# A change to a kernel

A Trainium2 kernel in raw Bass. Each change is traced through the code before it is run; then its result is given, and at the end why.

## The inputs

From the reference program:

~~~python
kernel_name = 'mk_prb_d1_jaxref_r8_2d1c0c'
~~~

The reference program's inputs, by name, type and shape:

~~~text
L0_attn_x: float32 [32, 256, 128]
L0_attn_wq: float32 [16, 128, 8]
L0_attn_bq: float32 [16, 1, 8]
L0_attn_wk: float32 [16, 128, 8]
L0_attn_bk: float32 [16, 1, 8]
L0_attn_wv: float32 [16, 128, 8]
L0_attn_bv: float32 [16, 1, 8]
L0_attn_wo: float32 [128, 128]
L0_attn_bo: float32 [128]
L0_ffn_W_r: float32 [128, 128]
L0_ffn_W_k: float32 [128, 128]
L0_ffn_W_v: float32 [128, 128]
L0_ffn_mu_r: float32 [128]
L0_ffn_mu_k: float32 [128]
~~~

## The kernel

This version passes the check below. Parts that the changes do not touch are left out, as marked.

~~~python
from contextlib import ExitStack
import concourse.bass as bass
from concourse import mybir
F32 = mybir.dt.float32
BF16 = mybir.dt.bfloat16
ALU = mybir.AluOpType
ACT = mybir.ActivationFunctionType
AX_X = mybir.AxisListType.X
P = 128
B, S, D = 32, 256, 128
H = 16
E = D // H
ST = S // P
# ... lines 14 to 16 left out
NG = H // G
SW = 32
VW = SW // 2
MW = VW + E + 1
# ... lines 21 to 23 left out
KS = TERMS * E
RG = P // 2
KE = KS + 3
Q_SLOTS = {"h": (0, 3, 1), "m": (3, 6, 2), "l": (4, 5, 1)}
K_SLOTS = {"h": (2, 5, 1), "m": (0, 6, 5), "l": (1, 2, 1)}
SPILLS = 5
HALF = H // 2
# ... lines 31 to 37 stand in the diff
WARM = 9
MAX_BANK = (0, 1, 2, 0, 1, 2, 0, 1, 0, 2, 1, 0, 2, 1, 0, 2)
def before_in_bank(v):
    return next(i for i in (*range(v - 1, -1, -1), *range(H - 1, v, -1)) if MAX_BANK[i] == MAX_BANK[v])
def rows_of(u):
    return u // HALF, (u % HALF) // 2, u % 2
def split_attention_ffn_kernel(nc, x, weights, columns, bo, out):
# ... lines 45 to 47 left out
    with ExitStack() as ctx:
# ... lines 49 to 52 left out
        def sem(name):
            return ctx.enter_context(nc.semaphore(name))
        w = sb("w", [P, 7, D])
        col = sb("col", [P, 5])
        bo_all = sb("bo_all", [P, D])
        ident = sb("ident", [P, P])
        ident16 = sb("ident16", [P, P], BF16)
        x_in = [sb(f"x_in{i}", [P, ST, D]) for i in range(TURN)]
        stats = sb("stats", [P, ST, 6])
        moments = sb("moments", [P, ST, 2])
# ... lines 63 to 67 left out
        xn = sb("xn", [P, ST, D])
        xn_t = [sb(f"xn_t{i}", [P, 1 + S]) for i in range(TURN)]
# ... lines 70 to 80 left out
        val = [sb(f"val{i}", [P, ST, H // 2, 3, VW]) for i in range(2)]
        mixed = sb("mixed", [P, 2, S])
        inv_den = sb("inv_den", [P, ST * H])
        att = sb("att", [P, ST * H, E])
        att_t = sb("att_t", [P, S])
        dx = sb("dx", [P, S])
        mixed_x = [sb(f"mixed_x{i}", [P, 2, S]) for i in range(2)]
        gate = sb("gate", [P, ST * D])
        act_r = sb("act_r", [P, S])
        act_sq = sb("act_sq", [P, S])
        ffn = sb("ffn", [P, ST * D])
        x_bo = [sb(f"x_bo{i}", [P, ST, D]) for i in range(TURN)]
        rest = [sb(f"rest{i}", [P, ST * D]) for i in range(2)]
        projected = sb("projected", [P, ST * D])
# ... lines 95 to 98 left out
        misc = [psum(f"misc{i}", [P, 2 * S]) for i in range(2)]
        def shift_in_bank(bank):
            return bank[0:2 * 3 * PR, 0:S // 2].bitcast(BF16)
        weights_in = sem("weights_in")
        ident_zero, ident_made, consts_made = sem("ident_zero"), sem("ident_made"), sem("consts_made")
        k_filled = [sem(f"k_filled{i}") for i in range(2)]
        val_made = sem("val_made")
        x_in_done = [sem(f"x_in_done{i}") for i in range(TURN)]
        stats_done, moments_done, var_done, rstd_done = (sem("stats_done"), sem("moments_done"), sem("var_done"),
                                                         sem("rstd_done"))
        tables_in = sem("tables_in")
        xn_done, xn_t_psum, xn_t_done = sem("xn_done"), sem("xn_t_psum"), sem("xn_t_done")
        qk_psum = [sem(f"{a}_psum") for a in "qk"]
        h_done = [sem(f"{a}_h_done") for a in "qk"]
        qk_rest_done = [sem(f"{a}_rest_done") for a in "qk"]
        m_done, l_done = sem("m_done"), sem("l_done")
        spill_done = sem("spill_done")
        ops_in = [sem(f"ops_in{i}") for i in range(2)]
        max_scores = [sem(f"max_scores{u}") for u in range(H)]
        max_done = [sem(f"max_done{u}") for u in range(H)]
        max_h = [sem(f"max_h{i}") for i in range(2)]
        max_rest1 = [sem(f"max_rest1_{i}") for i in range(2)]
        max_m = [sem(f"max_m{i}") for i in range(2)]
        max_split = [sem(f"max_split{i}") for i in range(2)]
        shift_psum = [sem(f"shift_psum{i}") for i in range(2)]
        shift_done = [sem(f"shift_done{i}") for i in range(2)]
        shift_in = [sem(f"shift_in{i}") for i in range(2)]
        exp_scores = [sem(f"exp_scores{u}") for u in range(H)]
        exp_done = [sem(f"exp_done{u}") for u in range(H)]
        val_psum, val_done = sem("val_psum"), sem("val_done")
        mix_psum = [sem(f"mix_psum{g}") for g in range(NG)]
        mixed_done, tokens_psum = sem("mixed_done"), sem("tokens_psum")
# ... lines 131 to 136 stand in the diff
        act_sq_done, ffn_psum, ffn_done = sem("act_sq_done"), sem("ffn_psum"), sem("ffn_done")
        x_bo_done, rest_done, y_done = sem("x_bo_done"), sem("rest_done"), sem("y_done")
        out_done = [sem(f"out_done{i}") for i in range(2)]
        N_WEIGHT_DMAS = 3
        def after(eng, semaphore, count):
            if not isinstance(count, int) or count > 0:
                eng.wait_ge(semaphore, count)
        def steps(eng, step, transfers=()):
            def straight(t):
                def n(d):
                    return min(t + d + 1, B)
                step(t, t % TURN, n, lambda d, m: 16 * m * n(d), lambda d: 16 * min((t + d) // 2 + 1, B // 2),
                     lambda d: 16 * min((t + d) // TURN + 1, B // TURN), lambda d: 0 <= t + d < B)
            for t in range(T_FIRST, TURN * LOOP[0]):
                straight(t)
            with eng.Fori(*LOOP) as k:
# ... lines 153 to 156 left out
                quad = {j: eng.compute_val(k * 16 + 16 * (j + 1)) for j in range(0, 3)}
# ... lines 158 to 163 left out
        out_dram = out.rearrange("b (n p) d -> b p n d", p=P)
        block = ctx.enter_context(nc.Block())
        @block.sync
        def _(sp):
            def load_x(b, parity):
                return sp.dma_start(x_in[parity][:, :, :], x_dram[b]).then_inc(x_in_done[parity], 16)
            load_x(0, 0)
            sp.dma_start(w[:, :, :], weights).then_inc(weights_in, 16)
            sp.dma_start(col[:, :], columns).then_inc(weights_in, 16)
            sp.dma_start(bo_all[:, :], bo.partition_broadcast(P)).then_inc(weights_in, 16)
            for b in range(1, TURN):
                load_x(b, b)
            def load_ops(half, p, spilled, before):
                after(sp, spill_done, spilled)
                after(sp, ops_in[half], before)
                for r in range(2):
                    src = spill[p].rearrange("a s (e g pr) c -> g (s e) a (pr c)", e=E, pr=PR)[2 * half + r]
                    sp.dma_start(ops[p][RG * r:RG * r + KS, half], src).then_inc(ops_in[half], 16)
# ... lines 182 to 187 left out
            def spill_l(p, n):
                slots = (Q_SLOTS["l"][0], TERMS + K_SLOTS["l"][0])
                sp.wait_ge(l_done, n(2))
                dst = spill[p].rearrange("a s p c -> (a s) p c")[slots[0]:slots[1] + 1:slots[1] - slots[0]]
                sp.dma_start(dst.rearrange("a p c -> p a c"), qk_l[:, :, :]).then_inc(spill_done, 16)
            def spill_part(p, part, tile, made, n):
                for a, slots in ((1, K_SLOTS[part]), (0, Q_SLOTS[part])):
                    sp.wait_ge(made[a], n(2))
                    dst = spill[p, a, slots[0]:slots[1]:slots[2]].rearrange("s p c -> p s c")
                    src = tile[:, a, :].unsqueeze(1).broadcast_to([P, len(range(*slots)), S])
                    sp.dma_start(dst, src).then_inc(spill_done, 16)
            def step(t, c, n, moved, paired, quad, live):
                p = c % 2
                if live(4) and live(0):
                    sp.wait_ge(x_bo_done, n(0))
                    sp.wait_ge(xn_done, n(0))
                    load_x(t + 4, c)
                if live(1):
                    after(sp, exp_scores[H - 1], n(-1))
                    load_ops(1, 1 - p, moved(1, SPILLS), moved(0, 2))
                if live(2):
                    after(sp, ops_in[0], moved(0, 2))
                    after(sp, ops_in[1], moved(0, 2))
                    after(sp, spill_done, moved(1, SPILLS))
                    spill_part(p, "h", qk_h, h_done, n)
                if live(0):
                    load_shift(1, p, n(0), moved(-1, 2))
                if live(2):
                    spill_part(p, "m", qk_m, (m_done, m_done), n)
                    spill_l(p, n)
                    after(sp, exp_scores[HALF - 1], n(0))
                    if not live(0):
                        sp.wait_ge(k_filled[p], 1)
# ... lines 221 to 230 stand in the diff
        @block.gpsimd
        def _(pool):
            nc.gpsimd.memset(ident[:, :], 0.0).then_inc(ident_zero, 1)
            pool.wait_ge(ident_zero, 1)
            nc.gpsimd.affine_select(out=ident[:, :], in_=ident[:, :], compare_op=ALU.not_equal, fill=1.0, base=0,
                                    pattern=[[-1, P]], channel_multiplier=1).then_inc(ident_made, 1)
            nc.gpsimd.memset(ops[1][:, :, 1, :, :], 1.0).then_inc(k_filled[1], 1)
            pool.wait_ge(consts_made, 1)
            def split_max(half, count, before):
                m, zero = neg_max[half], zeros[:, :, :, :]
                part = [max_parts[half][:, :, :, j, :] for j in range(3)]
                last_unit = HALF * (half + 1) - 1
                after(pool, max_done[last_unit], count)
                after(pool, shift_psum[half], before)
                nc.gpsimd.tensor_tensor(part[0], m[:, :, :, :], zero, ALU.add).then_inc(max_h[half], 1)
                pool.wait_ge(max_h[half], count)
                nc.gpsimd.tensor_tensor(max_rest[half][:, :, :, :], m[:, :, :, :], part[0],
                                        ALU.subtract).then_inc(max_rest1[half], 1)
                pool.wait_ge(max_rest1[half], count)
                nc.gpsimd.tensor_tensor(part[1], max_rest[half][:, :, :, :], zero, ALU.add).then_inc(max_m[half], 1)
                pool.wait_ge(max_m[half], count)
                nc.gpsimd.tensor_tensor(part[2], max_rest[half][:, :, :, :], part[1],
                                        ALU.subtract).then_inc(max_split[half], 1)
# ... lines 254 to 286 stand in the diff
                    pool.wait_ge(x_bo_done, n(-1))
# ... lines 288 to 295 stand in the diff
                    mix = mixed_x[p]
                    pool.wait_ge(xn_t_done, n(2))
                    after(pool, mu_dx_done, n(1))
                    nc.gpsimd.tensor_tensor(dx[:, :], cur, prev, ALU.subtract).then_inc(dx_done, 1)
                    pool.wait_ge(dx_done, n(2))
                    after(pool, gate_psum, n(0))
                    nc.gpsimd.tensor_tensor(mix[:, :, :], dx[:, :].unsqueeze(1).broadcast_to([P, 2, S]),
                                            col[:, C_MUR:C_MUK + 1].unsqueeze(2).broadcast_to([P, 2, S]),
                                            ALU.mult).then_inc(mu_dx_done, 1)
                    pool.wait_ge(mu_dx_done, n(2))
                    nc.gpsimd.tensor_tensor(mix[:, :, :], mix[:, :, :], prev.unsqueeze(1).broadcast_to([P, 2, S]),
                                            ALU.add).then_inc(mix_tokens_done, 1)
                if live(4):
                    pool.wait_ge(moments_done, n(4))
                    after(pool, xn_done, n(3))
# ... lines 311 to 322 stand in the diff
        @block.scalar
        def _(act):
            act.wait_ge(consts_made, 1)
            nc.scalar.activation(scratch[:, :], minus_half[:, :], ACT.Exp).then_inc(tables_in, 1)
            act.wait_ge(weights_in, 16 * N_WEIGHT_DMAS)
            def move_shift(half, bank, count, before):
                act.wait_ge(shift_psum[half], count)
                after(act, shift_in[half], before)
                nc.scalar.copy(shift[half][:, :], shift_in_bank(bank)).then_inc(shift_done[half], 1)
            def move_qk(a, bank, n, moved):
                act.wait_ge(qk_psum[a], n(2))
                after(act, qk_rest_done[a], n(1))
                if a == 1:
                    after(act, spill_done, moved(1, SPILLS))
                nc.scalar.activation(qk_h[:, a, :], bank[:, 0:S], ACT.Identity,
                                     bias=col[:, C_BQ + a:C_BQ + a + 1]).then_inc(h_done[a], 1)
            def step(t, c, n, moved, paired, quad, live):
                p = c % 2
                near, far = misc[p], misc[1 - p]
                if live(2):
                    move_qk(1, near, n, moved)
                    move_qk(0, far, n, moved)
                for u in range(H):
# ... lines 346 to 350 left out
                        nc.scalar.activation(probs[g % 2][:, u % G, :, :], bank_exp[u % 2][:, :, :], ACT.Exp,
                                             scale=SCALE).then_inc(exp_done[u], 1)
                    if u == 1 and live(0):
                        move_shift(1, near, n(0), moved(-1, 2))
# ... lines 355 to 389 stand in the diff
            for i in range(TURN):
                nc.vector.memset(xn_t[i][:, 0:1], 0.0)
            nc.vector.memset(zeros[:, :, :, :], 0.0)
            nc.vector.memset(eps[:, :], EPS)
            nc.vector.memset(minus_half[:, :], -0.5).then_inc(consts_made, 1)
            nc.vector.memset(bank_val[:, :, :], 0.0)
            nc.vector.memset(ops[0][:, :, 1, :, :], 1.0).then_inc(k_filled[0], 1)
            def fill_constants():
                nc.vector.tensor_scalar(w[:, W_VV, :], w[:, W_VV, :], 0.5, None, ALU.mult)
                nc.vector.tensor_copy(ident16[:, :], ident[:, :]).then_inc(consts_made, 1)
                for i in range(2):
                    blocks = val[i][:, :, :, :, :].rearrange("p n k b w -> p (n k) b w")
                    nc.vector.memset(blocks[:, :, :, 0:E], 0.0)
                    nc.vector.memset(blocks[:, :, :, E + 1:VW], 0.0)
                    nc.vector.memset(blocks[:, :, 1, E:E + 1], 0.0)
                    last = nc.vector.memset(blocks[:, :, 0:3:2, E:E + 1], 1.0)
                last.then_inc(val_made, 1)
            def take_high(a, bank, count, before):
                dve.wait_ge(h_done[a], count)
                after(dve, l_done, before)
                nc.vector.scalar_tensor_tensor(out=qk_rest[:, a, :], in0=bank[:, 0:S],
                                               scalar=col[:, C_BQ + a:C_BQ + a + 1], in1=qk_h[:, a, :],
                                               op0=ALU.add, op1=ALU.subtract).then_inc(qk_rest_done[a], 1)
            def normalise_first():
                dve.wait_ge(rstd_done, 1)
                for i in range(ST):
                    last = nc.vector.tensor_scalar(xn[:, i, :], x_in[0][:, i, :], moments[:, i, 0:1],
                                                   rstd[:, i:i + 1], ALU.subtract, ALU.mult)
                last.then_inc(xn_done, 1)
            def split_first():
                dve.wait_ge(qk_rest_done[0], 1)
                dve.wait_ge(qk_rest_done[1], 1)
                nc.vector.tensor_copy(qk_m[:, :, :], qk_rest[:, :, :]).then_inc(m_done, 1)
                dve.wait_ge(m_done, 1)
                nc.vector.tensor_tensor(qk_l[:, :, :], qk_rest[:, :, :], qk_m[:, :, :], ALU.subtract).then_inc(l_done, 1)
            def step(t, c, n, moved, paired, quad, live):
                p = c % 2
                near, far = misc[p], misc[1 - p]
# ... lines 428 to 434 stand in the diff
                        hf, pr, r = rows_of(v ^ 1)
                        dve.wait_ge(max_scores[v], n(ahead))
                        if v % HALF == 0:
# ... lines 438 to 448 stand in the diff
                        after(dve, att_t_psum, n(-2))
# ... lines 450 to 481 stand in the diff
            pe.wait_ge(ident_made, 1)
            for _ in range(WARM):
                nc.tensor.matmul(misc[0][:, 0:P], ident[:, :], ident[:, :], start=True, stop=True)
            def mix_values(g, count, before, parity):
                pe.wait_ge(exp_done[G * g + G - 1], count)
                if g == 0:
                    pe.wait_ge(val_done, count)
                    after(pe, mixed_done, before)
                fresh = g % 2 == 0
                for i in range(ST):
                    for j in range(G):
                        weights = val[parity][:, i, G * (g // 2) + j].rearrange("p b w -> p (b w)")
                        last = nc.tensor.matmul(bank_val[SW * j:SW * j + MW, g // 2, :],
                                                weights[:, 0:MW] if fresh else weights[:, VW:VW + MW],
                                                probs[g % 2][:, j, i, :], start=(fresh and i == 0),
                                                stop=(not fresh and i == ST - 1))
                last.then_inc(mix_psum[g], 1)
            def transpose_shift(half, bank):
                for st in range(ST):
                    last = nc.tensor.transpose(shift_in_bank(bank)[:, st * P:(st + 1) * P],
# ... lines 502 to 521 stand in the diff
                for u in range(H):
                    hf, pr, r = rows_of(u)
                    v, ahead = (u + LEAD) % H, 1 + (u + LEAD) // H
                    max_hf, max_pr, _ = rows_of(v)
                    if live(0):
# ... lines 527 to 534 stand in the diff
                        last_in_bank = before_in_bank(v)
                        after(pe, max_done[last_in_bank], n(ahead) if last_in_bank < v else n(ahead - 1))
                    for i in range(ST):
                        if live(0):
                            rows = slice(RG * r, RG * r + KE)
                            exp_mm = nc.tensor.matmul(bank_exp[r][:, i, :], ops[p][rows, hf, 1, pr, i * P:(i + 1) * P],
                                                      ops[p][rows, hf, 0, pr, :], start=True, stop=True)
                        if live(ahead) and not live(0):
                            rows, of = slice(RG * r, RG * r + KS), ops[(p + ahead) % 2]
                            nc.tensor.matmul(bank_exp[r][:, i, :], of[rows, max_hf, 0, max_pr, i * P:(i + 1) * P],
                                             of[rows, max_hf, 1, max_pr, :], start=True, stop=True)
                        if live(ahead):
                            rows, of = slice(RG * (1 - r), RG * (1 - r) + KS), ops[(p + ahead) % 2]
                            max_mm = nc.tensor.matmul(bank_max[MAX_BANK[v]][:, i, :],
                                                      of[rows, max_hf, 0, max_pr, i * P:(i + 1) * P],
                                                      of[rows, max_hf, 1, max_pr, :], start=True, stop=True)
                    if live(0):
# ... lines 552 to 634 stand in the diff
    import numpy as np
    import concourse.bacc as bacc
    from concourse.bass_utils import run_bass_kernel_spmd
    def by_rows(a):
        return a.reshape(2, PR, 2, -1, E).transpose(3, 4, 0, 2, 1).reshape(-1, D)
    def by_strips(a):
        return a.reshape(2, 2, G, *a.shape[1:]).transpose(0, 2, 1, *range(3, a.ndim + 2)).reshape(a.shape)
    def by_heads(a):
        return by_strips(a).transpose(1, 0, 2).reshape(-1, D)
    wo = by_strips(np.asarray(L0_attn_wo).T.reshape(H, E, D)).reshape(D, D)
# ... lines 645 to 658 left out
~~~

## The check

Each version is built for the chip and then run in the instruction-level simulator with its race detector on. The run must end, and the outputs must be finite and agree with the reference within bounds. A version can fail by a data race, a semaphore race, a deadlock, NaN or inf, wrong values, a read of memory that it has not written, or a refusal by the build. The simulator fills memory that was never written with NaN and refuses most reads of bytes that still belong to an earlier tile.

## Change 1, to the kernel above

~~~diff
--- before.py
+++ after.py
@@ -31,7 +31,7 @@
 PR = HALF // 2
 W_Q, W_K, W_V, W_O, W_R, W_KK, W_VV = range(7)
 C_BQ, C_BK, C_BV, C_MUR, C_MUK = range(5)
-T_FIRST, T_LAST = -4, B
+T_FIRST, T_LAST = -4, B + 1
 TURN = 4
 LOOP = (1, 7)
 LEAD = 2
@@ -131,6 +131,9 @@
         inv_done, att_done = sem("inv_done"), sem("att_done")
         att_t_psum, att_t_done, wo_psum = sem("att_t_psum"), sem("att_t_done"), sem("wo_psum")
         wo_done = sem("wo_done")
+        gate_half, tokens_half, ffn_half, xn_t_half = (sem("gate_half"), sem("tokens_half"), sem("ffn_half"),
+                                                       sem("xn_t_half"))
+        qk_half = [sem(f"{a}_half") for a in "qk"]
         dx_done, mu_dx_done, mix_tokens_done = sem("dx_done"), sem("mu_dx_done"), sem("mix_tokens_done")
         hidden_psum, gate_psum, act_r_done, gate_done = (sem("hidden_psum"), sem("gate_psum"), sem("act_r_done"),
                                                          sem("gate_done"))
@@ -221,10 +224,10 @@
                     load_ops(0, p, moved(2, SPILLS), moved(1, 2))
                 if live(1):
                     load_shift(0, 1 - p, n(1), moved(0, 2))
-                if live(-1):
-                    sp.wait_ge(y_done, n(-1))
-                    sp.dma_start(out_dram[t - 1], y[1 - p][:, :].rearrange("p (n d) -> p n d", n=ST)).then_inc(
-                        out_done[1 - p], 16)
+                if live(-2):
+                    sp.wait_ge(y_done, n(-2))
+                    sp.dma_start(out_dram[t - 2], y[p][:, :].rearrange("p (n d) -> p n d", n=ST)).then_inc(
+                        out_done[p], 16)
             steps(sp, step, (2, SPILLS))
             for i in range(2):
                 sp.wait_ge(out_done[i], 16 * (B // 2))
@@ -254,33 +257,31 @@
             def step(t, c, n, moved, paired, quad, live):
                 p = c % 2
                 if live(3) and live(2):
-                    pool.wait_ge(rstd_done, n(3))
-                    after(pool, xn_t_psum, n(2))
-                if live(2):
-                    if not live(1):
-                        pool.wait_ge(weights_in, 16 * N_WEIGHT_DMAS)
-                    after(pool, rest_done, n(-2))
-                    nc.gpsimd.tensor_tensor(x_bo[(c + 2) % TURN][:, :, :], x_in[(c + 2) % TURN][:, :, :],
-                                            bo_all[:, :].unsqueeze(1).broadcast_to([P, ST, D]),
-                                            ALU.add).then_inc(x_bo_done, 1)
-                if live(3) and live(2):
                     for i in range(ST):
                         last = nc.gpsimd.tensor_scalar(xn[:, i, :], x_in[(c + 3) % TURN][:, i, :], moments[:, i, 0:1],
                                                        rstd[:, i:i + 1], ALU.subtract, ALU.mult)
                     last.then_inc(xn_done, 1)
                 if live(2):
+                    if not live(1):
+                        pool.wait_ge(weights_in, 16 * N_WEIGHT_DMAS)
+                    after(pool, rest_done, n(-2))
                     pool.wait_ge(qk_rest_done[0], n(2))
                     pool.wait_ge(qk_rest_done[1], n(2))
                     after(pool, spill_done, moved(1, SPILLS))
-                if live(0):
-                    pool.wait_ge(act_r_done, n(0))
-                    after(pool, ffn_psum, n(-1))
-                    nc.gpsimd.tensor_tensor(act_sq[:, :], act_r[:, :], act_r[:, :], ALU.mult).then_inc(act_sq_done, 1)
+                    nc.gpsimd.tensor_tensor(x_bo[(c + 2) % TURN][:, :, :], x_in[(c + 2) % TURN][:, :, :],
+                                            bo_all[:, :].unsqueeze(1).broadcast_to([P, ST, D]),
+                                            ALU.add).then_inc(x_bo_done, 1)
                 if live(2) and live(1):
                     nc.gpsimd.tensor_copy(qk_m[:, :, :], qk_rest[:, :, :]).then_inc(m_done, 1)
                     pool.wait_ge(m_done, n(2))
                     nc.gpsimd.tensor_tensor(qk_l[:, :, :], qk_rest[:, :, :], qk_m[:, :, :],
                                             ALU.subtract).then_inc(l_done, 1)
+                if live(0):
+                    pool.wait_ge(act_r_done, n(0))
+                    after(pool, ffn_psum, n(-1))
+                    nc.gpsimd.tensor_tensor(act_sq[:, :], act_r[:, :], act_r[:, :], ALU.mult).then_inc(act_sq_done, 1)
+                if live(1):
+                    split_max(0, n(1), n(0))
                 if live(-1):
                     pool.wait_ge(ffn_done, n(-1))
                     after(pool, y_done, n(-3))
@@ -288,8 +289,11 @@
                     nc.gpsimd.tensor_tensor(rest[1 - p][:, :], ffn[:, :],
                                             x_bo[(c - 1) % TURN][:, :, :].rearrange("p n d -> p (n d)"),
                                             ALU.add).then_inc(rest_done, 1)
-                if live(1):
-                    split_max(0, n(1), n(0))
+                if live(-2):
+                    pool.wait_ge(wo_done, n(-2))
+                    pool.wait_ge(rest_done, n(-2))
+                    after(pool, out_done[p], paired(-4))
+                    nc.gpsimd.tensor_tensor(y[p][:, :], projected[:, :], rest[p][:, :], ALU.add).then_inc(y_done, 1)
                 if live(2):
                     src = xn_t[(c + 2) % TURN]
                     prev, cur = src[:, 0:S], src[:, 1:1 + S]
@@ -311,12 +315,9 @@
                     nc.gpsimd.tensor_tensor(var_eps[:, :], moments[:, :, 1], eps[:, :], ALU.add).then_inc(var_done, 1)
                     pool.wait_ge(var_done, n(4))
                     nc.gpsimd.tensor_tensor(rstd[:, :], var_eps[:, :], minus_half[:, :], ALU.pow).then_inc(rstd_done, 1)
-                if live(-1):
-                    pool.wait_ge(wo_done, n(-1))
-                    pool.wait_ge(rest_done, n(-1))
-                    after(pool, out_done[1 - p], paired(-3))
-                    nc.gpsimd.tensor_tensor(y[1 - p][:, :], projected[:, :], rest[1 - p][:, :],
-                                            ALU.add).then_inc(y_done, 1)
+                if live(4):
+                    pool.wait_ge(rstd_done, n(4))
+                    after(pool, xn_t_psum, n(3))
                 if live(1):
                     split_max(1, n(1), n(0))
             steps(pool, step, (SPILLS,))
@@ -355,35 +356,37 @@
                     if u == 1 and live(-1):
                         act.wait_ge(mix_psum[NG - 1], n(-1))
                         nc.scalar.copy(mixed[:, :, :], bank_val[:, :, :]).then_inc(mixed_done, 1)
+                    if u == 3 and live(-2):
+                        act.wait_ge(wo_psum, n(-2))
+                        after(act, y_done, n(-3))
+                        nc.scalar.copy(projected[:, :], far[:, 0:ST * D]).then_inc(wo_done, 1)
+                    if u == 3 and live(1):
+                        act.wait_ge(val_psum, n(1))
+                        after(act, hidden_psum, n(0))
+                        if not live(0):
+                            act.wait_ge(val_made, 1)
+                        nc.scalar.copy(val[1 - p][:, :, :, 0:3:2, 0:E].rearrange("p n k s e -> p (n k) s e"),
+                                       near[:, 0:S].rearrange("p (k s e) -> p k s e", s=2, e=E)).then_inc(
+                            val_done, 1)
                     if u == 3 and live(0):
+                        act.wait_ge(hidden_psum, n(0))
+                        after(act, act_sq_done, n(-1))
+                        nc.scalar.activation(act_r[:, :], near[:, S:2 * S], ACT.Relu).then_inc(act_r_done, 1)
+                    if u == 7 and live(0):
                         act.wait_ge(gate_psum, n(0))
                         after(act, ffn_done, n(-1))
                         nc.scalar.activation(gate[:, :], near[:, 0:S], ACT.Tanh, scale=0.5).then_inc(gate_done, 1)
-                    if u == 7 and live(3):
+                    if u == 8 and live(1):
+                        move_shift(0, near, n(1), moved(0, 2))
+                    if u == 11 and live(3):
                         act.wait_ge(xn_t_psum, n(3))
-                        nc.scalar.copy(xn_t[(c + 3) % TURN][:, 1:1 + S], near[:, S:2 * S]).then_inc(xn_t_done, 1)
-                    if u == 7 and live(-1):
+                        after(act, att_t_psum, n(-1))
+                        nc.scalar.copy(xn_t[(c + 3) % TURN][:, 1:1 + S], far[:, 0:S]).then_inc(xn_t_done, 1)
+                    if u == 11 and live(-1):
                         act.wait_ge(att_t_psum, n(-1))
                         after(act, wo_psum, n(-2))
-                        nc.scalar.activation(att_t[:, :], far[:, 0:S], ACT.Identity,
+                        nc.scalar.activation(att_t[:, :], far[:, S:2 * S], ACT.Identity,
                                              bias=col[:, C_BV:C_BV + 1]).then_inc(att_t_done, 1)
-                    if u == 9 and live(1):
-                        move_shift(0, far, n(1), moved(0, 2))
-                    if u == 11 and live(1):
-                        act.wait_ge(val_psum, n(1))
-                        act.wait_ge(hidden_psum, n(1))
-                        if not live(0):
-                            act.wait_ge(val_made, 1)
-                        nc.scalar.copy(val[1 - p][:, :, :, 0:3:2, 0:E].rearrange("p n k s e -> p (n k) s e"),
-                                       far[:, 0:S].rearrange("p (k s e) -> p k s e", s=2, e=E)).then_inc(
-                            val_done, 1)
-                    if u == 11 and live(-1):
-                        act.wait_ge(wo_psum, n(-1))
-                        after(act, y_done, n(-2))
-                        nc.scalar.copy(projected[:, :], near[:, 0:ST * D]).then_inc(wo_done, 1)
-                    if u == 13 and live(1):
-                        after(act, act_sq_done, n(0))
-                        nc.scalar.activation(act_r[:, :], far[:, S:2 * S], ACT.Relu).then_inc(act_r_done, 1)
             steps(act, step, (2, SPILLS))
         @block.vector
         def _(dve):
@@ -428,7 +431,7 @@
                 by_head = far[:, :].rearrange("p (k w) -> p k w", w=VW)
                 for u in range(H):
                     v, ahead = (u + LEAD) % H, 1 + (u + LEAD) // H
-                    if u == 11 and live(4):
+                    if u == 5 and live(4):
                         dve.wait_ge(stats_done, n(4))
                         after(dve, xn_done, n(3))
                     if live(ahead):
@@ -438,11 +441,24 @@
                             after(dve, max_split[hf], n(ahead - 1))
                         nc.vector.tensor_reduce(out=neg_max[hf][:, :, r, pr], in_=bank_max[MAX_BANK[v]][:, :, :], axis=AX_X,
                                                 op=ALU.max, negate=True).then_inc(max_done[v], 1)
-                    if u == 1 and live(2):
+                    if u == 0 and live(2):
+                        take_high(1, near, n(2), n(1))
                         take_high(0, far, n(2), n(1))
                         if not live(1):
                             split_first()
-                    if u == 5 and live(-1):
+                    if u == 3 and live(4):
+                        dve.wait_ge(x_in_done[c], quad(4))
+                        after(dve, moments_done, n(3))
+                        for i in range(ST):
+                            last = nc.vector.bn_stats(stats[:, i, :], x_in[c][:, i, :])
+                        last.then_inc(stats_done, 1)
+                    if u == 5 and live(4):
+                        for i in range(ST):
+                            last = nc.vector.bn_aggr(moments[:, i, :], stats[:, i, :])
+                        last.then_inc(moments_done, 1)
+                        if not live(3):
+                            normalise_first()
+                    if u == 7 and live(-1):
                         dve.wait_ge(tokens_psum, n(-1))
                         nc.vector.reciprocal(inv_den[:, :], by_head[:, :, E]).then_inc(inv_done, 1)
                         dve.wait_ge(inv_done, n(-1))
@@ -450,32 +466,17 @@
                         nc.vector.tensor_tensor(att[:, :, :], by_head[:, :, 0:E],
                                                 inv_den[:, :].unsqueeze(2).broadcast_to([P, ST * H, E]),
                                                 ALU.mult).then_inc(att_done, 1)
-                    if u == 7 and live(4):
-                        dve.wait_ge(x_in_done[c], quad(4))
-                        after(dve, moments_done, n(3))
-                        for i in range(ST):
-                            last = nc.vector.bn_stats(stats[:, i, :], x_in[c][:, i, :])
-                        last.then_inc(stats_done, 1)
-                    if u == 9 and live(0):
+                    if u == 11 and live(3) and not live(2):
+                        dve.wait_ge(weights_in, 16 * N_WEIGHT_DMAS)
+                        dve.wait_ge(ident_made, 1)
+                        fill_constants()
+                    if u == 12 and live(0):
                         dve.wait_ge(ffn_psum, n(0))
                         dve.wait_ge(gate_done, n(0))
-                        after(dve, xn_t_done, n(3))
                         after(dve, rest_done, n(-1))
                         nc.vector.scalar_tensor_tensor(out=ffn[:, :], in0=gate[:, :], scalar=1.0,
                                                        in1=near[:, 0:S], op0=ALU.add,
                                                        op1=ALU.mult).then_inc(ffn_done, 1)
-                    if u == 11 and live(4):
-                        for i in range(ST):
-                            last = nc.vector.bn_aggr(moments[:, i, :], stats[:, i, :])
-                        last.then_inc(moments_done, 1)
-                        if not live(3):
-                            normalise_first()
-                    if u == 11 and live(3) and not live(2):
-                        dve.wait_ge(weights_in, 16 * N_WEIGHT_DMAS)
-                        dve.wait_ge(ident_made, 1)
-                        fill_constants()
-                    if u == 15 and live(3):
-                        take_high(1, far, n(3), n(2))
             steps(dve, step, (SPILLS,))
         @block.tensor
         def _(pe):
@@ -502,20 +503,58 @@
                                                max_parts[half][:, st].rearrange("p r j k -> p (r j k)"),
                                                ident16[:, :])
                 last.then_inc(shift_psum[half], 1)
-            def project(c, n, live):
-                moving = xn_t[(c + 3) % TURN][:, 1:1 + S]
+            LOWER, UPPER, BOTH = slice(0, RG), slice(RG, P), slice(0, P)
+            def project_begin(c, n, live):
+                moving = xn_t[(c + 3) % TURN]
                 near, far = misc[c % 2], misc[1 - c % 2]
                 pe.wait_ge(xn_t_done, n(3))
+                after(pe, att_t_done, n(-1))
+                after(pe, ffn_done, n(0))
                 if not live(2):
                     pe.wait_ge(weights_in, 16 * N_WEIGHT_DMAS)
-                after(pe, val_done, n(1))
-                after(pe, act_r_done, n(1))
-                if not live(1):
+                if not live(0):
                     after(pe, qk_rest_done[0], n(2))
-                nc.tensor.matmul(far[:, 0:S], w[:, W_K, :], moving, start=True, stop=True).then_inc(qk_psum[1], 1)
-                after(pe, wo_done, n(-1))
-                after(pe, ffn_done, n(0))
-                nc.tensor.matmul(near[:, 0:S], w[:, W_Q, :], moving, start=True, stop=True).then_inc(qk_psum[0], 1)
+                    after(pe, qk_rest_done[1], n(2))
+                    after(pe, val_done, n(1))
+                    after(pe, shift_done[0], n(1))
+                nc.tensor.matmul(far[:, 0:S], w[LOWER, W_K, :], moving[LOWER, 1:1 + S], start=True,
+                                 stop=False).then_inc(qk_half[1], 1)
+                nc.tensor.matmul(near[:, 0:S], w[UPPER, W_Q, :], moving[UPPER, 1:1 + S], start=True,
+                                 stop=False).then_inc(qk_half[0], 1)
+            def project_end(c, n):
+                moving = xn_t[(c + 3) % TURN]
+                near, far = misc[c % 2], misc[1 - c % 2]
+                pe.wait_ge(qk_half[1], n(3))
+                nc.tensor.matmul(far[:, 0:S], w[UPPER, W_K, :], moving[UPPER, 1:1 + S], start=False,
+                                 stop=True).then_inc(qk_psum[1], 1)
+                pe.wait_ge(qk_half[0], n(3))
+                nc.tensor.matmul(near[:, 0:S], w[LOWER, W_Q, :], moving[LOWER, 1:1 + S], start=False,
+                                 stop=True).then_inc(qk_psum[0], 1)
+            def gate_rows(rows, i, p, bank, start, stop):
+                return nc.tensor.matmul(bank[:, i * D:(i + 1) * D], mixed_x[p][rows, 0, i * P:(i + 1) * P],
+                                        w[rows, W_R, :], start=start, stop=stop)
+            def ffn_rows(rows, i, bank, start, stop):
+                return nc.tensor.matmul(bank[:, i * D:(i + 1) * D], act_sq[rows, i * P:(i + 1) * P],
+                                        w[rows, W_VV, :], start=start, stop=stop)
+            def tokens_rows(rows, bank):
+                for st in range(ST):
+                    for i in range(2):
+                        k = (ST * st + i) * P
+                        last = nc.tensor.transpose(bank[:, k + rows.start:k + rows.stop],
+                                                   mixed[rows, i, st * P:(st + 1) * P], ident[rows, rows])
+                return last
+            def xn_t_rows(rows, bank):
+                for i in range(ST):
+                    last = nc.tensor.transpose(bank[:, i * P + rows.start:i * P + rows.stop], xn[rows, i, :],
+                                               ident[rows, rows])
+                return last
+            def att_t_rows(rows, bank):
+                for st in range(ST):
+                    k = S + st * P
+                    last = nc.tensor.transpose(bank[:, k + rows.start:k + rows.stop],
+                                               att[rows, st * H:(st + 1) * H].rearrange("p k e -> p (k e)"),
+                                               ident[rows, rows])
+                return last
             def step(t, c, n, moved, paired, quad, live):
                 p = c % 2
                 near, far = misc[p], misc[1 - p]
@@ -527,8 +566,15 @@
                         if u % HALF == 0:
                             pe.wait_ge(shift_in[hf], moved(0, 2))
                         after(pe, exp_done[(u - 2) % H], n(0) if u >= 2 else n(-1))
-                    if u == HALF and live(2) and not live(1):
-                        project(c, n, live)
+                    if live(2) and not live(1):
+                        if u == 12:
+                            project_begin(c, n, live)
+                        if u == 13:
+                            project_end(c, n)
+                    if u == 7 and live(-1):
+                        pe.wait_ge(tokens_half, n(-1))
+                    if u == 11 and live(3):
+                        pe.wait_ge(xn_t_half, n(3))
                     if live(ahead):
                         if v % HALF == 0:
                             pe.wait_ge(ops_in[max_hf], moved(ahead, 2))
@@ -552,83 +598,93 @@
                         exp_mm.then_inc(exp_scores[u], 1)
                     if live(ahead):
                         max_mm.then_inc(max_scores[v], 1)
+                    if u == 1 and live(-1):
+                        mix_values(3, n(-1), n(-2), 1 - p)
                     if u == 1 and live(0):
                         pe.wait_ge(max_split[1], n(0))
-                        pe.wait_ge(act_r_done, n(0))
                         after(pe, qk_rest_done[1], n(2))
+                        after(pe, ffn_done, n(-1))
                         transpose_shift(1, near)
-                    if u == 1 and live(-1):
-                        mix_values(3, n(-1), n(-2), 1 - p)
-                    if u == 3 and live(0):
-                        pe.wait_ge(shift_done[1], n(0))
+                    if u == 3 and live(-2):
+                        pe.wait_ge(att_t_done, n(-2))
+                        after(pe, qk_rest_done[0], n(2))
+                        for i in range(ST):
+                            last = nc.tensor.matmul(far[:, i * D:(i + 1) * D], att_t[:, i * P:(i + 1) * P],
+                                                    w[:, W_O, :], start=True, stop=True)
+                        last.then_inc(wo_psum, 1)
+                    if u == 3 and live(1):
+                        after(pe, shift_done[1], n(0))
+                        after(pe, qk_rest_done[1], n(2))
                         for i in range(ST):
                             last = nc.tensor.matmul(near[:, i * D:(i + 1) * D],
-                                                    mixed_x[p][:, 0, i * P:(i + 1) * P], w[:, W_R, :],
-                                                    start=True, stop=True)
-                        last.then_inc(gate_psum, 1)
-                    if u == 3 and live(-1):
-                        pe.wait_ge(mixed_done, n(-1))
-                        after(pe, qk_rest_done[0], n(2))
-                        after(pe, wo_done, n(-2))
-                        for st in range(ST):
-                            for i in range(2):
-                                k = ST * st + i
-                                last = nc.tensor.transpose(far[:, k * P:(k + 1) * P],
-                                                           mixed[:, i, st * P:(st + 1) * P], ident[:, :])
-                        last.then_inc(tokens_psum, 1)
-                    if u == 5 and live(0):
-                        mix_values(0, n(0), n(-1), p)
-                    if u == 7 and live(0):
-                        pe.wait_ge(act_sq_done, n(0))
-                        pe.wait_ge(gate_done, n(0))
-                        for i in range(ST):
-                            last = nc.tensor.matmul(near[:, i * D:(i + 1) * D], act_sq[:, i * P:(i + 1) * P],
-                                                    w[:, W_VV, :], start=True, stop=True)
-                        last.then_inc(ffn_psum, 1)
-                    if u == 7 and live(3):
-                        pe.wait_ge(xn_done, n(3))
-                        after(pe, qk_rest_done[1], n(2))
-                        for i in range(ST):
-                            last = nc.tensor.transpose(near[:, S + i * P:S + (i + 1) * P], xn[:, i, :], ident[:, :])
-                        last.then_inc(xn_t_psum, 1)
-                    if u == 7 and live(-1):
-                        pe.wait_ge(att_done, n(-1))
-                        for st in range(ST):
-                            last = nc.tensor.transpose(far[:, st * P:(st + 1) * P],
-                                                       att[:, st * H:(st + 1) * H].rearrange("p k e -> p (k e)"),
-                                                       ident[:, :])
-                        last.then_inc(att_t_psum, 1)
-                    if u == 9 and live(0):
-                        mix_values(1, n(0), n(-1), p)
-                    if u == 9 and live(1):
-                        pe.wait_ge(max_split[0], n(1))
-                        after(pe, att_t_done, n(-1))
-                        after(pe, qk_rest_done[0], n(2))
-                        if not live(0):
-                            pe.wait_ge(consts_made, 2)
-                        transpose_shift(0, far)
-                    if u == 11 and live(1):
-                        pe.wait_ge(shift_done[0], n(1))
-                        for i in range(ST):
-                            last = nc.tensor.matmul(far[:, i * D:(i + 1) * D],
                                                     xn_t[(c + 1) % TURN][:, 1 + i * P:1 + (i + 1) * P], w[:, W_V, :],
                                                     start=True, stop=True)
                         last.then_inc(val_psum, 1)
-                        pe.wait_ge(mix_tokens_done, n(1))
-                        nc.tensor.matmul(far[:, S:2 * S], w[:, W_KK, :], mixed_x[1 - p][:, 1, :],
+                    if u == 3 and live(0):
+                        pe.wait_ge(shift_done[1], n(0))
+                        pe.wait_ge(mix_tokens_done, n(0))
+                        nc.tensor.matmul(near[:, S:2 * S], w[:, W_KK, :], mixed_x[p][:, 1, :],
                                          start=True, stop=True).then_inc(hidden_psum, 1)
+                    if u == 5 and live(0):
+                        mix_values(0, n(0), n(-1), p)
+                        after(pe, val_done, n(1))
+                        pe.wait_ge(act_r_done, n(0))
+                        gate_rows(BOTH, 1, p, near, True, True)
+                    if u == 6 and live(-1):
+                        pe.wait_ge(mixed_done, n(-1))
+                        after(pe, wo_done, n(-2))
+                        after(pe, qk_rest_done[0], n(2))
+                    if u == 6 and live(0):
+                        gate_rows(LOWER, 0, p, near, True, False).then_inc(gate_half, 1)
+                    if u == 6 and live(-1):
+                        tokens_rows(UPPER, far).then_inc(tokens_half, 1)
+                    if u == 7 and live(-1):
+                        tokens_rows(LOWER, far).then_inc(tokens_psum, 1)
+                    if u == 7 and live(0):
+                        pe.wait_ge(gate_half, n(0))
+                        gate_rows(UPPER, 0, p, near, False, True).then_inc(gate_psum, 1)
+                    if u == 9 and live(1):
+                        pe.wait_ge(max_split[0], n(1))
+                        after(pe, gate_done, n(0))
+                        after(pe, val_done, n(1))
+                        after(pe, qk_rest_done[1], n(2))
+                        if not live(0):
+                            pe.wait_ge(consts_made, 2)
+                        transpose_shift(0, near)
+                    if u == 9 and live(0):
+                        mix_values(1, n(0), n(-1), p)
+                        pe.wait_ge(act_sq_done, n(0))
+                        pe.wait_ge(gate_done, n(0))
+                        after(pe, shift_done[0], n(1))
+                        ffn_rows(BOTH, 1, near, True, True)
+                    if u == 10 and live(3):
+                        pe.wait_ge(xn_done, n(3))
+                        after(pe, qk_rest_done[0], n(2))
+                    if u == 10 and live(-1):
+                        pe.wait_ge(att_done, n(-1))
+                    if u == 10 and live(0):
+                        ffn_rows(LOWER, 0, near, True, False).then_inc(ffn_half, 1)
+                    if u == 10 and live(-1):
+                        last = att_t_rows(UPPER, far)
+                        if not live(3):
+                            last.then_inc(xn_t_half, 1)
+                    if u == 10 and live(3):
+                        xn_t_rows(UPPER, far).then_inc(xn_t_half, 1)
                     if u == 11 and live(-1):
-                        pe.wait_ge(att_t_done, n(-1))
-                        after(pe, ffn_done, n(0))
-                        after(pe, xn_t_done, n(3))
-                        for i in range(ST):
-                            last = nc.tensor.matmul(near[:, i * D:(i + 1) * D], att_t[:, i * P:(i + 1) * P],
-                                                    w[:, W_O, :], start=True, stop=True)
-                        last.then_inc(wo_psum, 1)
+                        if not live(3):
+                            pe.wait_ge(xn_t_half, t + 4)
+                        att_t_rows(LOWER, far).then_inc(att_t_psum, 1)
+                    if u == 11 and live(3):
+                        xn_t_rows(LOWER, far).then_inc(xn_t_psum, 1)
+                    if u == 11 and live(0):
+                        pe.wait_ge(ffn_half, n(0))
+                        ffn_rows(UPPER, 0, near, False, True).then_inc(ffn_psum, 1)
                     if u == 13 and live(0):
                         mix_values(2, n(0), n(-1), p)
+                    if u == 14 and live(3) and (live(1) or not live(2)):
+                        project_begin(c, n, live)
                     if u == 15 and live(3) and (live(1) or not live(2)):
-                        project(c, n, live)
+                        project_end(c, n)
             steps(pe, step, (2,))
 def kernel(L0_attn_x, L0_attn_wq, L0_attn_bq, L0_attn_wk, L0_attn_bk, L0_attn_wv, L0_attn_bv, L0_attn_wo, L0_attn_bo,
            L0_ffn_W_r, L0_ffn_W_k, L0_ffn_W_v, L0_ffn_mu_r, L0_ffn_mu_k):
~~~

### Trace

1. The hunks in order.
- `T_LAST` becomes `B + 1` = 33.
- Semaphores `gate_half`, `tokens_half`, `ffn_half`, `xn_t_half` and `qk_half[2]` are added.
- SP stores image t-2 from `y[p]` into `out_done[p]`.
- Pool: the `rstd_done`/`xn_t_psum` waits move to the tail of the previous step. `x_bo`, `act_sq` and `split_max(0)` are reordered, and `y` is made for image t-2.
- ACT: the copies out of `misc` move. `projected` is read from far at u=3 for image t-2, `val`/`act_r` from near at u=3, gate at u=7, `shift[0]` from near at u=8, `xn_t`/`att_t` from far at u=11.
- DVE: both `take_high` calls at u=0, stats at u=3, aggregate at u=5, att at u=7, ffn at u=12.
- PE: `project` splits into begin and end. Gate, ffn, tokens, xn_t and att_t split by `LOWER`/`UPPER` rows. wo for image t-2 writes far at u=3.

2. Geometry. `misc[i]` is [128, 512] fp32, 2 KiB per partition, which is one bank. Near and far swap every step: near at t is far at t+1. Every PE write to near or far therefore needs every ACT or DVE reader of that bank to be finished, whichever columns it reads.

3. Pool waits. At t=-3 the tail waits for `rstd_done` n(4)=2 and `xn_t_psum` n(3)=1. The xn of t=-2 needs n(3)=2 and n(2)=1, so the values agree. At t=28 image 31 is covered by the tail of t=27. At t=-4 `xn_t_psum` n(3)=0 is skipped, and image 0 goes through `normalise_first`, which waits for `rstd_done`. The removed waits are accounted for.

4. Could Pool's new order lock? `act_sq` needs `act_r_done` (ACT u=3), which needs `hidden_psum` (PE u=3), which needs `mix_tokens_done` n(0), made by Pool two steps earlier. `split_max(0)` needs `max_done[7]`, made at u=5. `gate_psum` comes at u=7. The tail needs `xn_t_psum` at u=11, which needs xn from Pool's top. `split_max(1)` needs v=15 at u=13. No cycle is visible.

5. The y slots. Image t-2 uses `y[p]`, last stored for image t-4, and `paired(-4)` gives (t-4)//2+1 stores: at t=5 that is one, image 1. In the loop the offsets for c=0..3 are -1,-1,0,0, and the old `paired(-3)` took -1,0,0,1. The loop's helper definitions are left out. At t=33 image 31 is stored, and the final wait of 16·16 is reached.

6. `xn_t_half`. Images 0..31 give 32 increments at t=-3..28. At t=29 `att_t_rows(UPPER, far)` gives the 33rd, and the wait is t+4=33. At t=32 it is 36 against 36. The counts match, and `t` is used as an integer only where `live(3)` is false, in the straight tail.

7. Is an accumulation cut by a second start in its bank? The Trainium skill's PSUM page says that a first matmul clears the written bits of the whole bank in its quadrants. Gate's i=1 (`BOTH`, u=5) precedes i=0 LOWER (u=6) and UPPER (u=7), and between those two only far is written. Ffn does the same at u=9, 10 and 11. Begin and end of project at u=14/15 (12/13 at t=-2) have no other write to these two banks between them. No partial sum is lost.

8. Row tiles into one bank. LOWER and UPPER writes are separated by `gate_half`, `tokens_half`, `ffn_half`, `xn_t_half` and `qk_half` waits. At u=11 both LOWER transposes into far follow the `xn_t_half` wait. Operands such as `xn[rows, i, :]` with `ident[rows, rows]` are [64,128] by [64,64] and fill 64 output columns, so the shapes fit.

9. Near at u=3: does PE's hidden matmul collide with ACT's val copy? `val_psum` is raised first, but ACT also waits for `hidden_psum` n(0) before copying, so the hidden write is done. PE's next near write waits for `val_done` n(1) and `act_r_done` n(0). For xn_t and att_t, ACT waits for both psum semaphores before the first far read. These close.

10. The hand-over from near at t to far at t+1. DVE's ffn reads near at u=12:
`in1=near[:, 0:S] ... .then_inc(ffn_done, 1)`.
At t=10 `project_begin` at u=14 waits for `ffn_done` n(0)=11, which protects the wo write at t=11, u=3. But `project_begin` runs only with `live(3)`, so the last is at t=28. What protects t=30, 31 and 32?

11. At t=30 PE's u=1 block has `after(pe, ffn_done, n(-1))` = 30, covering image 29 before wo writes far. At t=31 the same line waits for 31, covering image 30. That block is under `if u == 1 and live(0)`.

12. At t=32, `live(0)` is false. At t=31, p=1, so near=`misc[1]`, and DVE reads `misc[1][:, 0:256]` for image 31. At t=32, p=0, so far=`misc[1]`. PE in order from ffn's UPPER matmul at t=31:
- t=31, u=12..15: waits on `exp_done`, `mix_values(2)` included.
- t=32, u=1: `mix_values(3)` waits for `exp_done[15]` at 32.
- t=32, u=3, `live(-2)` (image 30): `pe.wait_ge(att_t_done, n(-2))` = 31, `after(pe, qk_rest_done[0], n(2))` = 32, then the wo matmuls into `far[:, i*D:(i+1)*D]`, columns 0..255 of `misc[1]`.

13. Does any of these imply `ffn_done` at 32? `att_t_done`=31 comes from ACT at t=31, u=11, fed by the att_t LOWER transposes, which PE issues before ffn UPPER. `exp_done[15]` comes from ACT after PE's scores. PE's waits between are on ACT only. The printed ACT copies for t=31 after u=11 and t=32 up to u=3 await PE (`mix_psum`, `wo_psum`) or Pool (`y_done` n(-3)=30, image 29), none of them DVE's ffn of image 31. `max_done` waits are under `live(ahead)`, false here. ACT's lines around the exponent are left out, but score and probability waits need nothing from ffn. Pool waits for `ffn_done` n(-1)=32 at t=32, yet nothing PE awaits before u=3 follows from it.

14. So the DVE read of `misc[1]` and the PE write of the same bytes are unordered. The same gap at t=33 does no harm: far is then `misc[0]`, last read by ACT's att_t copy of image 30, and `att_t_done` n(-2)=32 covers that.

15. Weighing. Counts, accumulation groups and row tiles close. The one open place is in the drain: wo of image 30 at t=32 against ffn of image 31, with no semaphore path. It lies in straight code, so a detector that follows ordering meets it on every schedule. DVE may in fact finish earlier in time, which would hide it only from a timing-based check. The forecast is a data race in PSUM.

Verdict before the run: it fails with a data race (chance of passing: 14 in 100).

### Result

The version failed with a data race.

~~~text
PsumBankConflict: PSUM bank conflict (core 0): PE WRITE(misc1) and the earlier DVE READ(misc1) both use PSUM bank 7, partitions 0-31, and nothing orders them: the earlier instruction is DVE instruction #821 and engine PE is only synchronized with DVE instructions through #820.
Prior Instruction I-2945 : DVE TensorScalarPtr wait:S[rest_done]>=31 out=[dt.float32@ffn_set:[[256, 128], [1, 256]]] in=[dt.float32@gate_set:[[256, 128], [1, 256]], 1, dt.float32@misc1_set:[[512, 128], [1, 256]]] op0=AluOpType.add reverse0=False op1=AluOpType.mult reverse1=False apply_transpose=False is_tensor_scalar_addr=False is_scalar_tensor_tensor=True is_tensor_tensor_scan=False negate_second_output=False  update:S[ffn_done]++1
Current Instruction I-5506 :  PE Matmult wait:S[q_rest_done]>=32 out=[dt.float32@misc1_set:[[512, 128], [1, 128]]] in=[dt.float32@w_set+384:[[896, 128], [1, 128]], dt.float32@att_t_set:[[256, 128], [1, 128]]] start_tensor_calc=True stop_tensor_calc=True tile_size=(128, 128) tile_position=(0, 0) 
~~~

## Trying a fix

Steps 10 to 13 found this fault. I-2945 is DVE's `ffn` read of `misc1` at t=31, its `rest_done` wait of 31 being n(-1); I-5506 is PE's `W_O` matmul at t=32, waiting for `qk_rest_done` at 32. The `wo` block at u=3 needs `ffn_done` n(-1).

~~~diff
--- before.py
+++ after.py
@@ -608,4 +608,5 @@
                     if u == 3 and live(-2):
                         pe.wait_ge(att_t_done, n(-2))
+                        after(pe, ffn_done, n(-1))
                         after(pe, qk_rest_done[0], n(2))
                         for i in range(ST):
~~~

At t=32 the new wait asks for 32, which DVE reaches with the ffn of image 31, so the read precedes the write. No cycle appears: that ffn needs only `ffn_psum`, `gate_done` and `rest_done` of image 30, none of which waits for this matmul. Earlier steps already wait for the same count at u=1. The other writes of the drain follow `wo_done`, `att_done` and `att_t_done`. A fault after I-5506 that the stop hid is the remaining risk. Chance of passing: 88 in 100.

The patched version passed the check.

The pass confirms that DVE's read now precedes PE's write; the patched version was not run on a chip. The patch cures the fault, drops no line of the change and gives up only the unsafe overlap.

"needs only" is false: in DVE's order that ffn also follows att's waits, `tokens_psum` and `att_t_psum`. PE raises both counts before this matmul, so no cycle comes of them. The argument also rests on ACT's left-out lines around the exponent; that the patched run ended settles it. "The other writes of the drain follow" fits the writes to the `misc` banks at t=32 and t=33 but is too wide before: at t=30 `transpose_shift(1, near)` waits directly for none of the three, and PE's wait for `exp_done[15]` at u=1 places it after ACT's `att_t` copy.

## Why change 1 failed

The Trainium skill's PSUM page gives the rule: two engines on one bank and quadrant must be ordered by semaphore.

In the passing kernel `wo` ran at u=11 behind `after(pe, ffn_done, n(0))`, which asked for 32 at t=31 and again at t=32, so it covered the drain too.

A chip has the same gap. If the accesses overlap it raises `PSUM_COLLISION`, and a write that lands early replaces the ffn input.

The trace in hindsight. The forecast was right and for the real cause. Steps 10 to 13 decided it. Step 13 is false in "PE's waits between are on ACT only": `after(pe, qk_rest_done[0], n(2))` is a wait on DVE, as step 12 itself lists. It asks for an older DVE increment and does not cover ffn. Step 7's "only far is written" holds among the `misc` banks only: score matmuls into `bank_exp` and `bank_max` also run in between, which leaves its conclusion standing. Step 5 rested partly on left-out loop helpers, step 13 partly on left-out ACT lines. The failing result settles that no unseen line orders this pair. The trace named no second fault, and the patched version showed none.

To carry over. When an instruction is moved to another step of a software pipeline, work out its waits in the fill and drain steps as well, where guards such as `live(3)` and `live(0)` can switch off the waits that protected its memory in the steady state.
